# A change to a kernel

A Trainium2 kernel in raw Bass. Each change is traced through the code before it is run; then its result is given, and at the end why.

## The inputs

From the reference program:

~~~python
kernel_name = 'mk_audio_tower_d2_tok_audfeat768_r4_f1310f'
~~~

The reference program's inputs, by name, type and shape:

~~~text
x: float32 [16, 512, 192]
L0_tok_w_qkv: float32 [576, 192]
L0_tok_b_qkv: float32 [576]
L0_tok_w_proj: float32 [192, 192]
L0_tok_b_proj: float32 [192]
L0_attn_qkv_w: float32 [576, 192]
L0_attn_qkv_b: float32 [576]
L0_attn_qkv_B: float32 [576, 192]
L0_attn_proj_w: float32 [192, 192]
L0_attn_proj_b: float32 [192]
L0_attn_proj_B: float32 [192, 192]
L0_ffn_ln1_g: float32 [192]
L0_ffn_ln1_b: float32 [192]
L0_ffn_qkv_w: float32 [192, 576]
L0_ffn_proj_w: float32 [192, 192]
L0_ffn_proj_b: float32 [192]
L0_ffn_ln2_g: float32 [192]
L0_ffn_ln2_b: float32 [192]
L0_ffn_gate_w: float32 [192, 8]
L0_ffn_gate_b: float32 [8]
L0_ffn_w1: float32 [8, 192, 768]
L0_ffn_b1: float32 [8, 768]
L0_ffn_w2: float32 [8, 768, 192]
L0_ffn_b2: float32 [8, 192]
L1_attn_w_qkv: float32 [576, 192]
L1_attn_w_proj: float32 [192, 192]
L1_attn_b_proj: float32 [192]
L1_ffn_w1: float32 [768, 192]
L1_ffn_b1: float32 [768]
L1_ffn_w2: float32 [192, 768]
L1_ffn_b2: float32 [192]
~~~

## The kernel

This version passes the check below. Parts that the changes do not touch are left out, as marked.

~~~python
from contextlib import ExitStack
import numpy as np
import concourse.bass as bass
from concourse import mybir
from concourse.alu_op_type import AluOpType as ALU
ACT = mybir.ActivationFunctionType
F32 = mybir.dt.float32
BF16 = mybir.dt.bfloat16
I32 = mybir.dt.int32
U8 = mybir.dt.uint8
U32 = mybir.dt.uint32
X = mybir.AxisListType.X
P = 128
B = 16
N_IN = 512
C = 192
HEADS = 12
# ... lines 18 to 23 left out
EXPERTS = 8
HIDDEN = 768
HT = HIDDEN // P
T = B * P
TG = 512
NG = T // TG
LN_EPS = 1e-5
SCALE = float(HD) ** -0.5
# ... lines 32 to 34 left out
ROUND = 12582912.0
STREAMS = 2
SHARED = {
# ... lines 38 to 97 left out
def build(nc, x, packed, w1, w2, out):
    with ExitStack() as ctx:
        def sb(name, shape, dt=F32):
            return ctx.enter_context(nc.sbuf_tensor(name, shape, dt))
        sems = {}
        def shared(name):
# ... lines 104 to 106 left out
            part, _, stage = name.partition("_")
            parts = SHARED.get(stage, ())
# ... lines 109 to 114 left out
        def sem(name):
            name = shared(name)[0]
            if name not in sems:
                sems[name] = ctx.enter_context(nc.semaphore(name))
            return sems[name]
        ps = [ctx.enter_context(nc.psum_tensor(f"ps{s}", [P, 4, 512], F32)) for s in range(STREAMS)]
        consts = sb("consts", [P, PACKED])
        def const(name):
            at, rows, cols = OFFSET[name]
            return consts[0:rows, at:at + cols]
        def chunks(name):
            return const(name).rearrange("p (c n) -> p c n", c=2)
        ident = sb("ident", [P, P])
        identb = sb("identb", [P, P], BF16)
# ... lines 129 to 134 stand in the diff
        ARENA = 9984
        FFW_AT = STREAMS * ARENA
        FEAT_AT = FFW_AT + HT * T // 2
        X3_AT = FEAT_AT + 2 * T
        XQ_AT = X3_AT + B * C
        big = sb("big", [P, XQ_AT + T])
        arena = big[:, 0:FFW_AT].rearrange("p (s n) -> p s n", s=STREAMS)
        featT = big[0:HC, FEAT_AT:X3_AT].rearrange("p (c n) -> p c n", c=2)
# ... lines 143 to 167 left out
        def f_take(n, rows=P):
# ... lines 169 to 187 left out
        def tk_take(n, rows=P):
# ... lines 189 to 237 left out
        TILES = 2 * T // P + EXPERTS - 1
        ROW = 2 * C
# ... lines 240 to 242 left out
        EARLY = tuple(range(EXPERTS - 1, 2, -1))
        LATE = (2, 1, 0)
# ... lines 245 to 248 left out
        def e_up(e, k):
            return e_all[:, e, k * HIDDEN:(k + 1) * HIDDEN]
        def e_down(e):
            return e_all[:, e, CHUNKS * HIDDEN:W_ROW].rearrange("p (m z) -> p m z", m=HT)
        def stage_set(at, down_at, up_from):
            parts = [big[:, at + k * HIDDEN:at + (k + 1) * HIDDEN] for k in range(2)] + [up_from]
            return parts, down_at.rearrange("p (m n) -> p m n", m=HT)
        w_stage = [stage_set(XQ_AT, consts[:, HIDDEN:HIDDEN + HT * C], consts[:, 0:HIDDEN]),
                   stage_set(X3_AT, big[:, 4352:4352 + HT * C], big[:, X3_AT + 2 * HIDDEN:X3_AT + 3 * HIDDEN]),
                   stage_set(X3_AT, big[:, X3_AT + 3 * HIDDEN:X3_AT + 3 * HIDDEN + HT * C],
                             big[:, X3_AT + 2 * HIDDEN:X3_AT + 3 * HIDDEN])]
        IN_TOK = 3
        lists_at = XQ_AT + 2 * HIDDEN
        def lists(at, words):
            return big[:, lists_at + at:lists_at + at + words]
# ... lines 264 to 270 stand in the diff
        placed = temp(256, 256).rearrange("p (k b e) -> p k b e", k=2, b=B)
        places = temp(512, 128).rearrange("p (b e) -> p b e", b=B)
        place_f = temp(640, 32).rearrange("p (k b) -> p k b", k=2)
        place_i = temp(672, 32).bitcast(I32).rearrange("p (k b) -> p k b", k=2)
        tile_sums = [temp(704 + 12 * k, 12) for k in range(4)]
        upto = temp(256, TILES * EXPERTS).rearrange("p (i e) -> p i e", i=TILES)
        tile_f = temp(752, TILES)
        tile_e = temp(792, TILES).bitcast(I32)
        b1_parts = temp(832, P)[0:EXPERTS * HT, :].bitcast(BF16).rearrange("p (k n) -> p k n", k=2)
        row_parts = consts[:, 3072:3072 + B * ROW // 2].bitcast(BF16).rearrange("p (b n) -> p b n", b=B)
        e_he = [big[:, k * HIDDEN:(k + 1) * HIDDEN] for k in range(2)]
        e_hi, e_lo = ([big[:, 1536 + part * HIDDEN + k * HIDDEN // 2:1536 + part * HIDDEN + (k + 1) * HIDDEN // 2].bitcast(
            BF16) for k in range(2)] for part in range(2))
        e_x = [big[:, 3072 + 256 * k:3072 + 256 * k + 192].bitcast(BF16) for k in range(2)]
        e_xe = [big[:, 3264 + 256 * k:3264 + 256 * k + 64].bitcast(BF16) for k in range(2)]
# ... lines 286 to 302 stand in the diff
        def stores(k):
            return (TILES - k + 3) // 4
        L1_GROUPS = B // 2
# ... lines 306 to 322 left out
        def l1_take(n, rows=P):
# ... lines 324 to 375 left out
        def _(sp):
            pw_at = {name: OFFSET[name][0] for name in ("tok_pw", "at_pw", "ff_pw")}
            def load_consts(lo, hi, done):
                sp.dma_start(consts[:, lo:hi], packed[:, lo:hi]).then_inc(sem(done), 16)
            def load_spread(name, done):
# ... lines 381 to 385 left out
                sp.dma_start(spread(name)[HD:HD + 1, 0:C], packed[0:1, at + 2 * C:at + 3 * C]).then_inc(sem(done), 16)
            def load_qkv(name, done):
                at = OFFSET[name][0]
                for to, of, n in QKV_ORDER:
                    src = packed[:, at:at + 6 * C].rearrange("p (c n) -> p c n", c=2)[:, :, of:of + n]
                    sp.dma_start(f_weights(name)[:, :, to:to + n], src).then_inc(sem(done), 16)
            load_qkv("tok_w", "tok_consts_loaded")
            load_consts(OFFSET["tok_b"][0], pw_at["tok_pw"], "tok_consts_loaded")
            def load_x(n):
                if n >= 2:
                    sp.wait_ge(sem("tk_piece"), PIECES * (n - 1))
                sp.dma_start(tk_x[n % 2][0:HC], x[n]).then_inc(sem(f"tk_x{n % 2}"), 16)
            load_x(0)
            load_x(1)
            sp.wait_ge(sem("pw_zero"), 3)
            load_spread("tok_pw", "tk_pw")
            load_qkv("at_w", "consts_loaded")
            load_consts(OFFSET["at_b"][0], pw_at["at_pw"], "consts_loaded")
            load_qkv("ff_w", "consts_loaded")
# ... lines 405 to 413 stand in the diff
                sp.dma_start(a[0:HC, :], w1[e, :, 0, :]).then_inc(sem(done), 16)
                sp.dma_start(a[HC:P, :], w1[e, 0:32, 1, :]).then_inc(sem(done), 16)
                sp.dma_start(b[0:64, :], w1[e, 32:HC, 1, :]).then_inc(sem(done), 16)
                sp.dma_start(b[64:P, :], w1[e, 0:64, 0, :]).then_inc(sem(done), 16)
                sp.dma_start(c[0:32, :], w1[e, 64:HC, 0, :]).then_inc(sem(done), 16)
                sp.dma_start(c[32:P, :], w1[e, :, 1, :]).then_inc(sem(done), 16)
                sp.dma_start(down, w2[e]).then_inc(sem(done), 16)
# ... lines 421 to 423 left out
            for n, e in enumerate(EARLY):
                if 0 < n < IN_TOK:
                    sp.wait_ge(sem("w_early"), 7 * n)
                    load_expert(e, 2)
                elif n >= IN_TOK:
                    sp.wait_ge(sem("tk_proj"), B)
                    sp.wait_ge(sem("w_early"), 7 * n)
                    load_expert(e, 0)
            sp.wait_ge(sem("w_early"), 7 * len(EARLY))
            load_expert(LATE[0], 0)
            sp.wait_ge(sem("gate_xturned"), B)
            load_expert(LATE[1], 1)
            sp.wait_ge(sem("b1_parts"), 2)
            sp.dma_start(b1s.rearrange("k m n -> m k n"), b1_parts).then_inc(sem("b1_stored"), 16)
            sp.wait_ge(sem("b1_stored"), 16)
            sp.wait_ge(sem("w_zeros"), EXPERTS)
            for k in range(2):
                sp.dma_start(e_all[64 + 32 * k:65 + 32 * k, :, 4 * HIDDEN:5 * HIDDEN],
# ... lines 442 to 457 stand in the diff
                sp.wait_ge(sem("q_result_" + "dp"[g % 2]), g // 2 + 1)
                for w in range(WINDOWS):
                    sp.dma_start(out.rearrange("b (q w) c -> w q b c", w=WINDOWS)[w][:, 4 * g:4 * g + 4, :],
                                 hs[w * WQ:(w + 1) * WQ, 4 * g:4 * g + 4, :]).then_inc(sem("stored"), 16)
            sp.wait_ge(sem("stored"), 16 * WINDOWS * NG)
        flat_arena = arena[:, :, :].rearrange("p s n -> p (s n)")
        gelu_out = flat_arena[:, 0:HT * T].rearrange("p (m n) -> p m n", m=HT)
# ... lines 465 to 471 stand in the diff
        w1_s = flat_arena[:, q_end:q_end + HT * C].rearrange("p (m n) -> p m n", m=HT)
        w1_q = bf(q_end + HT * C, HT * C // 2).rearrange("p (m n) -> p m n", m=HT)
        q_end2 = q_end + HT * C + HT * C // 2
        csb = flat_arena[0:HC, q_end2:q_end2 + 2 * P].rearrange("p (c n) -> p c n", c=2)
        assert q_end2 + 2 * P <= STREAMS * ARENA
        oq = flat_arena[:, q_end:q_end + B * C].rearrange("p (b n) -> p b n", b=B)
        q_xn = big[:, 0:B * C].rearrange("p (b c) -> p b c", b=B)
# ... lines 479 to 487 left out
        def _(pool):
# ... lines 489 to 492 left out
            nc.gpsimd.memset(ident[:, :], 0.0).then_inc(sem("mask_zero"), 1)
# ... lines 494 to 500 left out
            for r in range(GROUPS):
                nc.gpsimd.affine_select(out=f_pick, in_=f_pick, compare_op=ALU.not_equal, fill=-1.0, base=-32 * r,
                                        pattern=[[-1, 4], [0, P]], channel_multiplier=1).then_inc(sem("f_ready"), 1)
                pool.wait_ge(sem("f_ready"), 9 + r)
            for m in (identb, ident):
                nc.gpsimd.affine_select(out=m[:, :], in_=m[:, :], compare_op=ALU.not_equal, fill=1.0, base=0,
                                        pattern=[[-1, P]], channel_multiplier=1).then_inc(sem("masks_ready"), 1)
            nc.gpsimd.memset(ones[:, :], 1.0).then_inc(sem("masks_ready"), 1)
            nc.gpsimd.iota(iota8[:, :], pattern=[[1, EXPERTS]], base=0, channel_multiplier=0,
                           allow_small_or_imprecise_dtypes=True).then_inc(sem("masks_ready"), 1)
            for k in range(3):
                nc.gpsimd.affine_select(out=pick[:, :, :], in_=pick[:, :, :], compare_op=ALU.not_equal, fill=1.0,
# ... lines 513 to 525 stand in the diff
                k = 2 if n < IN_TOK else 0
                parts, down = w_stage[k]
                if n == IN_TOK:
                    pool.wait_ge(sem("tk_proj"), B)
                pool.wait_ge(sem("w_stage0"), 16 * 7 * (n + 1))
                nc.gpsimd.memset(e_up(e, 4), 0.0).then_inc(sem("w_zeros"), 1)
                for k in range(3):
                    for half in range(2):
                        cols = slice(half * HIDDEN // 2, (half + 1) * HIDDEN // 2)
                        nc.gpsimd.tensor_copy(e_up(e, k)[:, cols], parts[k][:, cols]).then_inc(sem("w_hi"), 1)
                for m in range(0, HT, 2):
                    nc.gpsimd.tensor_copy(e_down(e)[:, m:m + 2, 0:C], down[:, m:m + 2, :]).then_inc(sem("w_hi"), 1)
                pool.wait_ge(sem("w_hi"), 9 * n + 9)
                pool.wait_ge(sem("w_zeros"), n + 1)
                for half in range(2):
                    cols = slice(half * HIDDEN // 2, (half + 1) * HIDDEN // 2)
                    nc.gpsimd.tensor_tensor(e_up(e, 3)[:, cols], parts[0][:, cols], e_up(e, 0)[:, cols],
                                            ALU.subtract).then_inc(sem("w_early"), 1)
                    nc.gpsimd.tensor_tensor(e_up(e, 4)[0:64, cols], parts[1][0:64, cols], e_up(e, 1)[0:64, cols],
                                            ALU.subtract).then_inc(sem("w_early"), 1)
# ... lines 546 to 565 stand in the diff
                if j >= 8:
                    pool.wait_ge(sem(f"m_taken{j % 8}"), 16 * (j // 8))
                nc.gpsimd.indirect_dma_start(
                    out=taken[j], out_offset=None, in_=ys,
                    in_offset=bass.IndirectOffsetOnAxis(ap=place_i[:, j % 2, j // 2:j // 2 + 1], axis=0)).then_inc(
                        sem(f"m_taken{j % 8}"), 16)
            pool.wait_ge(sem("moe_done"), 1)
            nc.gpsimd.memset(big[:, 14336:14336 + B * HEADS * 32], 0.0).then_inc(sem("a_zero"), 1)
            nc.gpsimd.memset(l1_vx[:, :, :, HD:HD + 1].rearrange("p b h o -> p (b h) o"), 1.0).then_inc(sem("a_ones"), 1)
            def kernel_lo(i):
                pool.wait_ge(*after("t_exp", i + 1))
                for k, part in enumerate((kernel32(i), kernel_part(i, 0))):
                    blocks = part.rearrange("p (h n) -> p h n", n=P)
                    nc.gpsimd.affine_select(out=blocks, in_=blocks, compare_op=ALU.not_equal, fill=0.0, base=0,
                                            pattern=[[0, HEADS], [-1, P]],
                                            channel_multiplier=1).then_inc(sem("t_masked"), 1)
                pool.wait_ge(*after("t_masked", 2 * i + 2))
                nc.gpsimd.tensor_tensor(kernel_part(i, 1), kernel32(i), kernel_part(i, 0),
                                        ALU.subtract).then_inc(sem("t_klo"), 1)
# ... lines 585 to 609 left out
        def act_turned_all(act, pre, dst, gain=None, bias=None):
            for t in range(0, B, 2):
                act.wait_ge(sem(f"{pre}_xturned"), t + 2)
                bank = ps[t // 8][0:HC, t % 8 // 2, :].rearrange("p (t c n) -> p c t n", t=2, c=2)
                for c in range(2):
# ... lines 615 to 617 left out
                    else:
                        last = nc.scalar.activation(to, bank[:, c], ACT.Identity, bias=bias[:, c:c + 1],
                                                    scale=gain[:, c:c + 1])
                last.then_inc(sem(f"{pre}_feat"), 1)
        @block.tensor
        def _(pe):
# ... lines 624 to 691 left out
            def tk_pv(u):
# ... lines 693 to 696 left out
                for banks in ((0, 1), (2,)):
                    pe.wait_ge(sem("tk_p"), GROUPS * u + banks[-1] + 1)
                    for w in range(WINDOWS):
                        for k in range(2):
                            for r in banks:
                                for par in range(2):
                                    v = HEADS // 2 * co + 2 * r + par
                                    at = r * TB + (2 * w + k) * P + par * WQ
                                    last = nc.tensor.matmul(
                                        out_tile(v)[:, w * WQ:(w + 1) * WQ], tk_ve[n % 2][:, 2 * w + k, head_at(v), :],
                                        f_pT[u % 2][:, at:at + WQ], start=(k == 0), stop=(k == 1),
                                        skip_group_check=True)
# ... lines 709 to 810 left out
            def f_turned_scores(u):
# ... lines 812 to 816 left out
                for slot in range(4):
# ... lines 818 to 822 left out
                    for r in range(GROUPS):
                        q, k = f_operands(u, 4 * r + slot)
                        last = nc.tensor.matmul(ps[1][:, r, cols], k, q, start=False, stop=True,
                                                skip_group_check=True)
# ... lines 827 to 852 left out
            for u in range(-1, U + 1):
# ... lines 854 to 868 left out
                if u + 1 < U:
                    f_turned_scores(u + 1)
                if piece is not None and ahead:
                    f_v_product(u + V_AHEAD)
            pe_turn_all(pe, "gate")
            pe.wait_ge(sem("gate_feat"), B // 2)
            nc.tensor.transpose(ps[0][0:EXPERTS * HT, 0, 3 * P:4 * P], const("b1"), ident[:, :]).then_inc(
                sem("b1_turned"), 1)
            for t in range(B):
                for c in range(2):
                    last = nc.tensor.matmul(ps[0][:, 0, t * EXPERTS:(t + 1) * EXPERTS],
                                            feat32[:, c, t * P:(t + 1) * P], chunks("gate_w")[:, c, :],
                                            start=(c == 0), stop=(c == 1))
            last.then_inc(sem("gate_logits"), 1)
            def turn_back(j):
                for s in range(2):
                    for c in range(2):
                        t = 2 * j + s
                        last = nc.tensor.transpose(turned_back(j)[:, s, c * HC:(c + 1) * HC],
                                                   feat32[:, c, t * P:(t + 1) * P], ident[0:HC, 0:HC])
                last.then_inc(sem("m_back"), 1)
# ... lines 890 to 918 stand in the diff
                last.then_inc(sem("m_turned"), 1)
            def m_up(i, expert):
                pe.wait_ge(sem("m_x"), i + 1)
                x = e_x[i % 2]
                sides = (x[:, 0:P], x[:, P:2 * P], x[:, 2 * P:3 * P], x[:, 0:P], e_xe[i % 2])
                for half, cols in enumerate(M_HALVES):
# ... lines 925 to 940 left out
            def m_down(i, expert):
# ... lines 942 to 944 left out
                for m in range(HT):
# ... lines 946 to 948 left out
                    cols = slice(m * P, (m + 1) * P)
                    for part, n in ((e_hi, 2 * C), (e_lo, C)):
                        last = nc.tensor.matmul(o[:, 0:n], part[i % 2][:, cols], e_at(expert, at, n),
# ... lines 952 to 959 stand in the diff
            m_turn(0)
            m_turn(1)
            experts = {}
            for i in range(-1, TILES + 1):
                if i + 1 < TILES:
                    experts[i + 1] = pe.value_load(tile_e[0:1, i + 1:i + 2], min_val=0, max_val=EXPERTS - 1)
                if 0 <= i and i + 2 < TILES:
# ... lines 967 to 973 left out
            pe.wait_ge(sem("m_y"), TILES)
# ... lines 975 to 994 left out
            def a_product(u):
# ... lines 996 to 999 left out
                for part in range(2):
# ... lines 1001 to 1007 left out
                    last.then_inc(sem("a_" + "qv"[part] + "made"), 1)
# ... lines 1009 to 1215 left out
        def _(act):
# ... lines 1217 to 1231 left out
            def tk_exp(u):
                act.wait_ge(sem("tk_t"), u + 1)
                for r in range(GROUPS):
                    nc.scalar.activation(f_pT[u % 2][:, r * TB:(r + 1) * TB], ps[1][:, r, :], ACT.Exp,
                                         scale=SCALE).then_inc(sem("tk_p"), 1)
# ... lines 1237 to 1290 left out
            def f_take_v(w):
                act.wait_ge(sem("f_vmade"), w + 1)
                nc.scalar.activation(f_ve[w % (V_AHEAD + 1)][:, :, 0:HD], f_v_out(w).rearrange("p (h d) -> p h d", d=HD),
                                     ACT.Copy).then_inc(sem("f_v"), 1)
            def f_max_out(u):
                act.wait_ge(sem("f_mturned"), u + 1)
                nc.scalar.activation(f_mT[u % 2], ps[0][0:HC, 0, 0:P // 2].bitcast(BF16),
                                     ACT.Copy).then_inc(sem("f_mT"), 1)
            def f_exp(u):
                act.wait_ge(sem("f_t"), u + 1)
                for r in range(GROUPS):
                    nc.scalar.activation(f_pT[u % 2][:, r * TB:(r + 1) * TB], ps[1][:, r, :], ACT.Exp,
                                         scale=SCALE).then_inc(sem("f_p"), 1)
# ... lines 1304 to 1331 left out
            def row_hi(j):
                act.wait_ge(sem("m_back"), j + 1)
                nc.scalar.activation(row_parts[:, 2 * j:2 * j + 2, 0:C], turned_back(j), ACT.Copy).then_inc(
                    sem("m_rows_hi"), 1)
            def late_hi(n):
                parts, down = w_stage[n % 2]
                act.wait_ge(sem(f"w_stage{n % 2}"), 16 * 7 * ((len(EARLY) + 1, 1, len(EARLY) + 2)[n]))
# ... lines 1339 to 1355 stand in the diff
                for half, cols in enumerate(M_HALVES):
                    act.wait_ge(sem("m_up"), 2 * i + half + 1)
                    nc.scalar.activation(e_he[i % 2][:, cols], m_hidden(half), ACT.Gelu).then_inc(sem("m_gelu"), 1)
            def m_hi(i):
                if i >= 2:
                    act.wait_ge(sem("m_down"), i - 1)
                for half, cols in enumerate(M_HALVES):
# ... lines 1363 to 1365 left out
                    nc.scalar.activation(e_hi[i % 2][:, cols], m_turned_hidden(half), ACT.Copy).then_inc(sem("m_hi"), 1)
# ... lines 1367 to 1383 left out
            def a_qT_out(t):
                act.wait_ge(*after("a_qturned", t + 1))
                nc.scalar.activation(qT_all[:, :, t * P:(t + 1) * P], ps[1][:, t % 4, 0:GROUPS * P].rearrange(
                    "p (g n) -> p g n", g=GROUPS), ACT.Copy).then_inc(sem("a_qT"), 1)
# ... lines 1388 to 1402 left out
            def uT(g):
                act.wait_ge(*after("t_uturned", g + 1))
                nc.scalar.activation(uT_parts.rearrange("p s n -> p (s n)"),
                                     ps[1][0:4 * HEADS, 2, 0:P].bitcast(BF16), ACT.Copy).then_inc(sem("t_uT"), 1)
# ... lines 1407 to 1449 left out
            for g in range(NG):
                for m in range(HT):
                    k = g * HT + m
                    act.wait_ge(sem("q_up"), k + 1)
                    nc.scalar.activation(gelu_out[:, m, g * TG:(g + 1) * TG], ps[k % 8 // 4][:, k % 4, :],
                                         ACT.Gelu, bias=const("q_b1")[:, m:m + 1],
                                         scale=small[:, 48 + m:49 + m]).then_inc(sem("q_gelu"), 1)
            act.wait_ge(sem("q_hscale"), 1)
            for g in range(1, NG):
                part = gelu_out[:, :, g * TG:(g + 1) * TG]
# ... lines 1460 to 1467 left out
        def _(dve):
# ... lines 1469 to 1483 left out
            def link(ins):
                chain[0] += 1
                ins.then_inc(sem("dve_chain"), 1)
                dve.wait_ge(sem("dve_chain"), chain[0])
# ... lines 1488 to 1541 left out
            def f_take_x(w):
# ... lines 1543 to 1545 left out
                scale = rstd[:, t:t + 1] if w < B else twice_rstd[:, 1, t:t + 1]
# ... lines 1547 to 1605 left out
            def f_x3(t):
                if t == 0:
                    dve.wait_ge(sem("w_early"), 7 * IN_TOK)
                nc.vector.tensor_scalar(x3[:, t, :], hs[:, t, :], meanvar[:, t, 0:1], twice_rstd[:, 0, t:t + 1],
                                        ALU.subtract, ALU.mult).then_inc(sem("f_x3"), 1)
            def f_row_max(u):
                dve.wait_ge(sem("f_s"), u + 1)
                nc.vector.tensor_reduce(f_mx[u % 2].rearrange("p (r n) -> p r n", r=GROUPS)[:, :, 0:4], ps[0][:, 0:3, :].rearrange("p b n -> p (b n)").rearrange(
                    "p (k n) -> p k n", n=P), X, ALU.max).then_inc(sem("f_max"), 1)
# ... lines 1615 to 1617 left out
            def f_residual(u):
# ... lines 1619 to 1626 left out
                if u >= B:
                    nc.vector.tensor_tensor(hs[:, t, :], hs[:, t, :], row, ALU.add).then_inc(sem("ff_sum"), 1)
# ... lines 1629 to 1653 left out
                f_between(u)
            rstd_all("n3")
            def normalize_all(pre, src):
                for t in range(B):
# ... lines 1658 to 1663 stand in the diff
                                        sem("gate_logits_kept"), 1)
            dve.wait_ge(sem("gate_logits_kept"), 1)
            dve.wait_ge(sem("ff_sum"), B)
            for t in range(B):
                ins = nc.vector.max(top8[:, t, :], logits[:, t, :])
            link(ins)
            link(nc.vector.tensor_tensor(gw[:, :, 0:1], top8[:, :, 1:2], top8[:, :, 0:1], ALU.subtract))
            nc.vector.tensor_copy(gw[:, :, 3:4], gw[:, :, 0:1]).then_inc(sem("moe_gap"), 1)
            for t in range(B):
                ins = nc.vector.max_index(idx8[:, t, :], top8[:, t, :], logits[:, t, :])
            link(ins)
            link(nc.vector.tensor_copy(gidx[:, :, :], idx8[:, :, 0:2]))
            for k in range(2):
# ... lines 1677 to 1683 stand in the diff
                                         ALU.add))
            for src, dst, by in ((0, 1, 8), (1, 2, 16), (2, 1, 32)):
                link(nc.vector.tensor_tensor(shifted(ranks[dst], 0), shifted(ranks[src], 0), shifted(ranks[src], by),
# ... lines 1687 to 1689 left out
            def row_lo(j):
                dve.wait_ge(sem("m_rows_hi"), j + 1)
                nc.vector.tensor_tensor(row_parts[:, 2 * j:2 * j + 2, C:ROW], turned_back(j),
                                        row_parts[:, 2 * j:2 * j + 2, 0:C], ALU.subtract).then_inc(sem("m_rows"), 1)
# ... lines 1694 to 1701 left out
            link(nc.vector.tensor_scalar(sums(0), ps[0][:, 0, 2 * P:2 * P + EXPERTS], 1.0 / P, 0.494, ALU.mult, ALU.add))
            link(nc.vector.tensor_scalar(sums(0), sums(0), ROUND, ROUND, ALU.add, ALU.subtract))
            for k in range(3):
                link(nc.vector.tensor_tensor(sums(k + 1), sums(k), sums(k, 1 << k), ALU.add))
            link(nc.vector.scalar_tensor_tensor(out=places, in0=sums(3, 1).unsqueeze(1).to_broadcast([P, B, EXPERTS]),
                                                scalar=float(P), in1=ps[0][:, 0, P:2 * P].rearrange("p (b e) -> p b e", b=B),
                                                op0=ALU.mult, op1=ALU.add))
# ... lines 1709 to 1714 stand in the diff
                                         iota_tiles.unsqueeze(2).to_broadcast([P, TILES, EXPERTS]), ALU.is_le))
# ... lines 1716 to 1727 stand in the diff
            link(nc.vector.tensor_tensor(gw[:, :, 1:2], gw[:, :, 1:2], gw[:, :, 2:3], ALU.mult))
            nc.vector.tensor_tensor(cw[:, :, :], chosen[:, 0], gw[:, :, 2:3].to_broadcast([P, B, EXPERTS]), ALU.mult)
# ... lines 1730 to 1753 stand in the diff
                if i >= 2:
# ... lines 1755 to 1761 stand in the diff
                for half, cols in enumerate((slice(0, 4 * P), slice(4 * P, HIDDEN))):
                    dve.wait_ge(*after("m_hi", 2 * i + half + 1))
                    nc.vector.tensor_tensor(e_lo[i % 2][:, cols], m_turned_hidden(half), e_hi[i % 2][:, cols],
                                            ALU.subtract).then_inc(sem("m_lo"), 1)
# ... lines 1766 to 1849 left out
            def rescale(g, it):
                s, x, rest, parts = l1_s[g % 4], scale_of(g, 0), scale_of(g, 1), x_parts[g % 4]
# ... lines 1852 to 2038 left out
            for g in range(NG):
                part = gelu_out[:, :, g * TG:(g + 1) * TG]
# ... lines 2041 to 2072 left out
def kernel(**inputs):
# ... lines 2074 to 2080 left out
    parts = {
# ... lines 2082 to 2110 left out
~~~

## The check

Each version is built for the chip and then run in the instruction-level simulator with its race detector on. The run must end, and the outputs must be finite and agree with the reference within bounds. A version can fail by a data race, a semaphore race, a deadlock, NaN or inf, wrong values, a read of memory that it has not written, or a refusal by the build. The simulator fills memory that was never written with NaN and refuses most reads of bytes that still belong to an earlier tile.

## Change 1, to the kernel above

~~~diff
--- before.py
+++ after.py
@@ -129,6 +129,8 @@
         ones = sb("ones", [P, P])
         pick = sb("pick", [4 * HEADS, HEADS, P], BF16)
         iota8 = sb("iota8", [P, EXPERTS])
+        iota_row = sb("iota_row", [P, P])
+        iota_p = sb("iota_p", [P, 1])
         hs = sb("hs", [P, B, C])
         logits = sb("logits", [P, B, EXPERTS])
         cw = sb("cw", [P, B, EXPERTS])
@@ -264,7 +266,7 @@
         below = lists(0, P // 2).bitcast(BF16)
         ones_b = lists(64, P // 2).bitcast(BF16)
         ranks = [lists(128 + 96 * k, 96).bitcast(BF16) for k in range(3)]
-        iota_tiles = lists(416, TILES)
+        iota_tiles = iota_row[:, 0:TILES]
         def temp(at, words):
             return consts[:, 1920 + at:1920 + at + words]
         chosen = temp(0, 256).rearrange("p (k b e) -> p k b e", k=2, b=B)
@@ -286,17 +288,28 @@
         e_row = [big[:, 3584 + 192 * k:3584 + 192 * (k + 1)].bitcast(BF16) for k in range(4)]
         e_y = [big[:, 32512 + C * k:32512 + C * (k + 1)] for k in range(4)]
         taken = [big[:, W_AT + C * k:W_AT + C * (k + 1)] for k in range(2 * B)]
-        xs = nc.dram_tensor("rows_dram", (TILES * P, ROW), BF16, kind="Internal").ap()
+        xs = nc.dram_tensor("rows_dram", (T, ROW), BF16, kind="Internal").ap()
         ys = nc.dram_tensor("results_dram", (TILES * P, C), F32, kind="Internal").ap()
         b1s = nc.dram_tensor("bias_dram", (2, EXPERTS * HT, P), BF16, kind="Internal").ap()
-        zero_row = big[:, 34560:34560 + ROW // 2].bitcast(BF16)
+        CHOICES = 2 * B
+        HOT = 8
+        slot_hot = big[:, X3_AT:X3_AT + CHOICES * P // 2].bitcast(BF16).rearrange("p (j n) -> p j n", j=CHOICES)
+        hot_words = CHOICES * TILES // 2
+        tile_hot_p = big[:, 4352:4352 + hot_words].bitcast(BF16).rearrange("p (j i) -> p j i", j=CHOICES)
+        tile_hot_t = big[:, X3_AT + 2048:X3_AT + 2048 + hot_words].bitcast(BF16).rearrange("p (j i) -> p j i", j=CHOICES)
+        place_tile, place_slot = temp(960, CHOICES), temp(992, CHOICES)
+        token_f, token_i = temp(1024, TILES), temp(1064, TILES).bitcast(I32)
+        FIRST_BIASED = 8
         M_HALVES = (slice(0, 4 * P), slice(4 * P, HIDDEN))
         def m_hidden(half):
             return ps[0][:, half, 0:(4 - 2 * half) * P]
         def m_x_out(i):
             return ps[0][:, 2 + i % 2, 0:ROW // 2].bitcast(BF16)
+        def m_bias_out(i):
+            return ps[0][:, 2 + i % 2, C:2 * C]
         def m_turned_hidden(half):
             return ps[1][:, half, 0:(4 - 2 * half) * P]
+        token_sums = ps[0][:, 0, 2 * P + 16:2 * P + 16 + 2 * TILES]
         def turned_back(j):
             bank = 1 + j % 7
             return ps[bank // 4][:, bank % 4, 0:2 * C].rearrange("p (s c) -> p s c", s=2)
@@ -405,9 +418,6 @@
             load_consts(OFFSET["ln1_g"][0], PACKED, "consts_loaded")
             load_spread("at_pw", "f_pw")
             load_spread("ff_pw", "f_pw")
-            sp.wait_ge(sem("m_zero"), 1)
-            sp.dma_start(xs.rearrange("(i p) n -> p i n", p=P),
-                         zero_row.unsqueeze(1).to_broadcast([P, TILES, ROW])).then_inc(sem("m_cleared"), 16)
             def load_expert(e, k):
                 (a, b, c), down = w_stage[k]
                 done = f"w_stage{k % 2}"
@@ -442,16 +452,11 @@
                              b1s[k:k + 1].rearrange("k (e m) n -> k e (m n)", e=EXPERTS)).then_inc(sem("b1_rows"), 16)
             sp.wait_ge(sem("w_late"), 1)
             load_expert(LATE[2], 0)
-            def load_rows(i):
-                if i >= 4:
-                    sp.wait_ge(sem("m_turned"), i - 3)
-                sp.dma_start(e_row[i % 4], xs[i * P:(i + 1) * P, :]).then_inc(sem(f"m_row{i % 4}"), 16)
-            sp.wait_ge(sem("m_sent"), 16 * 2 * B)
-            for i in range(4):
-                load_rows(i)
+            for j in range(B // 2):
+                sp.wait_ge(sem("m_rows"), j + 1)
+                sp.dma_start(xs.rearrange("(b p) n -> p b n", p=P)[:, 2 * j:2 * j + 2, :],
+                             row_parts[:, 2 * j:2 * j + 2, :]).then_inc(sem("m_kept"), 16)
             for i in range(TILES):
-                if i + 4 < TILES:
-                    load_rows(i + 4)
                 sp.wait_ge(sem("m_y"), i + 1)
                 sp.dma_start(ys[i * P:(i + 1) * P, :], e_y[i % 4]).then_inc(sem(f"m_stored{i % 4}"), 16)
             for g in range(NG):
@@ -465,7 +470,7 @@
         def bf(lo, words):
             return flat_arena[:, lo:lo + words].bitcast(BF16)
         feat32 = flat_arena[0:HC, 0:2 * T].rearrange("p (c n) -> p c n", c=2)
-        cwT = flat_arena[0:EXPERTS, 0:T]
+        cwT = big[0:EXPERTS, X3_AT:X3_AT + T]
         q_at = HT * T
         wq1T = bf(q_at, HT * P)[0:HC, :].rearrange("p (c n) -> p c n", c=2)
         q_end = q_at + HT * P + HT * C // 2
@@ -513,13 +518,14 @@
                                         base=-k, pattern=[[-4, HEADS], [0, P]],
                                         channel_multiplier=1).then_inc(sem("pick_ready"), 1)
                 pool.wait_ge(sem("pick_ready"), k + 1)
-            nc.gpsimd.memset(zero_row, 0.0).then_inc(sem("m_zero"), 1)
             nc.gpsimd.memset(ones_b, 1.0).then_inc(sem("m_lists"), 1)
             nc.gpsimd.memset(below, 1.0).then_inc(sem("m_lists"), 1)
             nc.gpsimd.memset(lists(128, 288), 0.0).then_inc(sem("m_lists"), 1)
-            nc.gpsimd.iota(iota_tiles, pattern=[[1, TILES]], base=0, channel_multiplier=0,
+            nc.gpsimd.iota(iota_row[:, :], pattern=[[1, P]], base=0, channel_multiplier=0,
                            allow_small_or_imprecise_dtypes=True).then_inc(sem("m_lists"), 1)
-            pool.wait_ge(sem("m_lists"), 4)
+            nc.gpsimd.iota(iota_p[:, :], pattern=[[0, 1]], base=0, channel_multiplier=1,
+                           allow_small_or_imprecise_dtypes=True).then_inc(sem("m_lists"), 1)
+            pool.wait_ge(sem("m_lists"), 5)
             nc.gpsimd.affine_select(out=below, in_=below, compare_op=ALU.is_gt, fill=0.0, base=0, pattern=[[1, P]],
                                     channel_multiplier=-1).then_inc(sem("m_lists"), 1)
             def split_expert(n, e):
@@ -546,20 +552,20 @@
                 for m in range(0, HT, 2):
                     nc.gpsimd.tensor_tensor(e_down(e)[:, m:m + 2, C:2 * C], down[:, m:m + 2, :],
                                             e_down(e)[:, m:m + 2, 0:C], ALU.subtract).then_inc(sem("w_early"), 1)
-            pool.wait_ge(sem("m_cleared"), 16)
             for n, e in enumerate(EARLY):
                 split_expert(n, e)
             pool.wait_ge(sem("f_out"), U)
             for e in LATE:
                 nc.gpsimd.memset(e_up(e, 4), 0.0).then_inc(sem("w_zeros"), 1)
-            pool.wait_ge(sem("m_places"), 1)
-            for t in range(B):
-                if t % 2 == 0:
-                    pool.wait_ge(sem("m_rows"), t // 2 + 1)
-                for k in range(2):
-                    nc.gpsimd.indirect_dma_start(
-                        out=xs, out_offset=bass.IndirectOffsetOnAxis(ap=place_i[:, k, t:t + 1], axis=0),
-                        in_=row_parts[:, t, :], in_offset=None).then_inc(sem("m_sent"), 16)
+            pool.wait_ge(sem("m_kept"), 16 * (B // 2))
+            pool.wait_ge(sem("m_tokens"), 1)
+            for i in range(TILES):
+                if i >= 4:
+                    pool.wait_ge(sem("m_turned"), i - 3)
+                nc.gpsimd.indirect_dma_start(
+                    out=e_row[i % 4], out_offset=None, in_=xs,
+                    in_offset=bass.IndirectOffsetOnAxis(ap=token_i[:, i:i + 1], axis=0)).then_inc(
+                        sem(f"m_row{i % 4}"), 16)
             for k in range(4):
                 pool.wait_ge(sem(f"m_stored{k}"), 16 * stores(k))
             for j in range(2 * B):
@@ -890,29 +896,34 @@
             for j in range(7):
                 turn_back(j)
             pe.wait_ge(sem("m_ranks"), 1)
-            pe.wait_ge(sem("m_lists"), 5)
+            pe.wait_ge(sem("m_lists"), 6)
             nc.tensor.matmul(ps[0][:, 0, P:2 * P], below, ranks[0][:, 64:192], start=True, stop=False)
             nc.tensor.matmul(ps[0][:, 0, P:2 * P], ones_b, ranks[2][:, 56:184], start=False, stop=True)
             nc.tensor.matmul(ps[0][:, 0, 2 * P:2 * P + EXPERTS], ones_b, ranks[2][:, 184:192], start=True,
                              stop=True).then_inc(sem("m_ranked"), 1)
             pe.wait_ge(sem("m_rows"), 1)
             turn_back(7)
+            pe.wait_ge(sem("m_hot_p"), 1)
+            for j in range(CHOICES):
+                if j % HOT == 0:
+                    pe.wait_ge(sem("m_slot_hot"), j // HOT + 2)
+                for part, hot in enumerate((tile_hot_t, tile_hot_p)):
+                    last = nc.tensor.matmul(token_sums[:, part * TILES:(part + 1) * TILES], slot_hot[:, j, :], hot[:, j, :],
+                                            start=(j == 0), stop=(j == CHOICES - 1), skip_group_check=True)
+            last.then_inc(sem("m_found"), 1)
             pe.wait_ge(sem("moe_cw"), 1)
             pe.wait_ge(sem("m_rows"), 8)
             for t in range(B):
                 last = nc.tensor.transpose(ps[1][0:EXPERTS, t // 4, (t % 4) * P:(t % 4 + 1) * P], cw[:, t, :],
                                            ident[:, :])
             last.then_inc(sem("moe_cwturned"), 1)
-            pe.wait_ge(sem("moe_cwT"), 1)
-            for t in range(B):
-                last = nc.tensor.matmul(ps[t // 8][:, t % 8 // 2, (t % 2) * C:(t % 2 + 1) * C],
-                                        cwT[:, t * P:(t + 1) * P], const("b2"), start=True, stop=True)
-                if t % 8 == 7:
-                    last.then_inc(sem("moe_bias2"), 1)
             def m_turn(i):
                 pe.wait_ge(sem(f"m_row{i % 4}"), 16 * (i // 4 + 1))
                 if i >= 2:
                     pe.wait_ge(sem("m_x"), i - 1)
+                t = i - FIRST_BIASED
+                if 0 <= t < B:
+                    nc.tensor.matmul(m_bias_out(i), cwT[:, t * P:(t + 1) * P], const("b2"), start=True, stop=True)
                 for c in range(3):
                     last = nc.tensor.transpose(m_x_out(i)[:, c * P:(c + 1) * P], e_row[i % 4][:, c * P:(c + 1) * P],
                                                identb[:, :])
@@ -952,8 +963,9 @@
                                                 start=(m == 0 and part is e_hi), stop=(m == HT - 1),
                                                 skip_group_check=True)
                 last.then_inc(sem("m_down"), 1)
-            pe.wait_ge(sem("moe_b2_added"), 2)
+            pe.wait_ge(sem("moe_cwT"), 1)
             pe.wait_ge(sem("m_tiles"), 1)
+            pe.wait_ge(sem("m_tokens"), 1)
             pe.wait_ge(sem("w_early"), 7 * len(EARLY))
             pe.wait_ge(sem("w_late"), len(LATE))
             pe.wait_ge(sem("b1_rows"), 32)
@@ -1339,17 +1351,20 @@
                 for k in range(3):
                     nc.scalar.activation(e_up(LATE[n], k), parts[k], ACT.Copy)
                 nc.scalar.activation(e_down(LATE[n])[:, :, 0:C], down, ACT.Copy).then_inc(sem("w_late_hi"), 1)
+            late_hi(0)
+            late_hi(1)
             for j in range(7):
                 row_hi(j)
             act.wait_ge(sem("moe_gap"), 1)
             nc.scalar.activation(gw[:, :, 1:2], gw[:, :, 3:4], ACT.Exp).then_inc(sem("moe_gapexp"), 1)
+            late_hi(2)
             row_hi(7)
-            late_hi(0)
+            act.wait_ge(sem("m_tile_hot"), 1)
+            act.wait_ge(sem("m_lists"), 6)
+            nc.scalar.activation(tile_hot_p, tile_hot_t, ACT.Copy, scale=iota_p[:, 0:1]).then_inc(sem("m_hot_p"), 1)
             act.wait_ge(sem("moe_cwturned"), 1)
             nc.scalar.activation(cwT, ps[1][0:EXPERTS, :, :].rearrange("p b n -> p (b n)"),
                                  ACT.Copy).then_inc(sem("moe_cwT"), 1)
-            late_hi(1)
-            late_hi(2)
             def m_gelu(i):
                 if i >= 2:
                     act.wait_ge(*after("m_hturned", 2 * (i - 1)))
@@ -1658,6 +1673,23 @@
                     nc.vector.tensor_scalar(x3[:, t, :], src[:, t, :], meanvar[:, t, 0:1], rstd[:, t:t + 1],
                                             ALU.subtract, ALU.mult).then_inc(sem(f"{pre}_xn"), 1)
             normalize_all("gate", x3)
+            def late_lo(n):
+                parts, down = w_stage[n % 2]
+                e = LATE[n]
+                dve.wait_ge(sem("w_late_hi"), n + 1)
+                dve.wait_ge(sem("w_zeros"), len(EARLY) + n + 1)
+                nc.vector.tensor_tensor(e_up(e, 3), parts[0], e_up(e, 0), ALU.subtract)
+                nc.vector.tensor_tensor(e_up(e, 4)[0:64, :], parts[1][0:64, :], e_up(e, 1)[0:64, :], ALU.subtract)
+                nc.vector.tensor_tensor(e_down(e)[:, :, C:2 * C], down, e_down(e)[:, :, 0:C], ALU.subtract).then_inc(
+                    sem("w_late"), 1)
+            dve.wait_ge(sem("b1_turned"), 1)
+            b1_rows = ps[0][0:EXPERTS * HT, 0, 3 * P:4 * P]
+            nc.vector.tensor_copy(b1_parts[:, 0, :], b1_rows).then_inc(sem("b1_parts"), 1)
+            dve.wait_ge(sem("b1_parts"), 1)
+            nc.vector.tensor_tensor(b1_parts[:, 1, :], b1_rows, b1_parts[:, 0, :], ALU.subtract).then_inc(
+                sem("b1_parts"), 1)
+            late_lo(0)
+            late_lo(1)
             dve.wait_ge(sem("gate_logits"), 1)
             nc.vector.tensor_tensor(logits[:, :, :], ps[0][:, 0, 0:B * EXPERTS].rearrange("p (b e) -> p b e", b=B),
                                     const("gate_b").unsqueeze(1).to_broadcast([P, B, EXPERTS]), ALU.add).then_inc(
@@ -1677,7 +1709,7 @@
                 ins = nc.vector.tensor_tensor(chosen[:, k], iota8[:, :].unsqueeze(1).to_broadcast([P, B, EXPERTS]),
                                               gidx[:, :, k:k + 1].to_broadcast([P, B, EXPERTS]), ALU.is_equal)
             link(ins)
-            dve.wait_ge(sem("m_lists"), 5)
+            dve.wait_ge(sem("m_lists"), 6)
             def shifted(v, by):
                 return v[:, 64 - by:192 - by]
             link(nc.vector.tensor_tensor(shifted(ranks[0], 0).rearrange("p (b e) -> p b e", b=B), chosen[:, 0], chosen[:, 1],
@@ -1709,6 +1741,26 @@
             link(nc.vector.tensor_tensor(placed, chosen, places.unsqueeze(1).to_broadcast([P, 2, B, EXPERTS]), ALU.mult))
             link(nc.vector.tensor_reduce(place_f, placed, X, ALU.add))
             nc.vector.tensor_copy(place_i, place_f).then_inc(sem("m_places"), 1)
+            flat_place = place_f.rearrange("p k b -> p (k b)")
+            link(nc.vector.tensor_scalar(place_tile, flat_place, 1.0 / P, -63.5 / P, ALU.mult, ALU.add))
+            link(nc.vector.tensor_scalar(place_tile, place_tile, ROUND, ROUND, ALU.add, ALU.subtract))
+            link(nc.vector.scalar_tensor_tensor(out=place_slot, in0=place_tile, scalar=-float(P), in1=flat_place,
+                                                op0=ALU.mult, op1=ALU.add))
+            nc.vector.tensor_tensor(tile_hot_t, iota_tiles.unsqueeze(1).to_broadcast([P, CHOICES, TILES]),
+                                    place_tile.unsqueeze(2).to_broadcast([P, CHOICES, TILES]), ALU.is_equal).then_inc(
+                                        sem("m_tile_hot"), 1)
+            for j in range(0, CHOICES, HOT):
+                nc.vector.tensor_tensor(slot_hot[:, j:j + HOT, :], iota_row[:, :].unsqueeze(1).to_broadcast([P, HOT, P]),
+                                        place_slot[:, j:j + HOT].unsqueeze(2).to_broadcast([P, HOT, P]),
+                                        ALU.is_equal).then_inc(sem("m_slot_hot"), 1)
+                if j == 0:
+                    dve.wait_ge(sem("m_hot_p"), 1)
+                    for k in range(2):
+                        last = nc.vector.scalar_tensor_tensor(
+                            out=tile_hot_t[:, k * B:(k + 1) * B, :], in0=tile_hot_t[:, k * B:(k + 1) * B, :],
+                            scalar=float(P), in1=iota_row[:, 0:B].unsqueeze(2).to_broadcast([P, B, TILES]),
+                            op0=ALU.mult, op1=ALU.mult)
+                    last.then_inc(sem("m_slot_hot"), 1)
             for j in range(4, 8):
                 row_lo(j)
             link(nc.vector.tensor_tensor(upto, sums(3).unsqueeze(1).to_broadcast([P, TILES, EXPERTS]),
@@ -1716,12 +1768,6 @@
             link(nc.vector.tensor_reduce(tile_f, upto, X, ALU.add))
             link(nc.vector.tensor_scalar(tile_f, tile_f, float(EXPERTS - 1), None, ALU.min))
             nc.vector.tensor_copy(tile_e, tile_f).then_inc(sem("m_tiles"), 1)
-            dve.wait_ge(sem("b1_turned"), 1)
-            b1_rows = ps[0][0:EXPERTS * HT, 0, 3 * P:4 * P]
-            nc.vector.tensor_copy(b1_parts[:, 0, :], b1_rows).then_inc(sem("b1_parts"), 1)
-            dve.wait_ge(sem("b1_parts"), 1)
-            nc.vector.tensor_tensor(b1_parts[:, 1, :], b1_rows, b1_parts[:, 0, :], ALU.subtract).then_inc(
-                sem("b1_parts"), 1)
             dve.wait_ge(sem("moe_gapexp"), 1)
             link(nc.vector.tensor_scalar(gw[:, :, 2:3], gw[:, :, 1:2], 1.0, None, ALU.add))
             link(nc.vector.reciprocal(gw[:, :, 2:3], gw[:, :, 2:3]))
@@ -1730,24 +1776,11 @@
             link(nc.vector.tensor_tensor(logits[:, :, :], chosen[:, 1], gw[:, :, 1:2].to_broadcast([P, B, EXPERTS]),
                                          ALU.mult))
             nc.vector.tensor_tensor(cw[:, :, :], cw[:, :, :], logits[:, :, :], ALU.add).then_inc(sem("moe_cw"), 1)
-            def late_lo(n):
-                parts, down = w_stage[n % 2]
-                e = LATE[n]
-                dve.wait_ge(sem("w_late_hi"), n + 1)
-                dve.wait_ge(sem("w_zeros"), len(EARLY) + n + 1)
-                nc.vector.tensor_tensor(e_up(e, 3), parts[0], e_up(e, 0), ALU.subtract)
-                nc.vector.tensor_tensor(e_up(e, 4)[0:64, :], parts[1][0:64, :], e_up(e, 1)[0:64, :], ALU.subtract)
-                nc.vector.tensor_tensor(e_down(e)[:, :, C:2 * C], down, e_down(e)[:, :, 0:C], ALU.subtract).then_inc(
-                    sem("w_late"), 1)
-            late_lo(0)
-            for half in range(2):
-                dve.wait_ge(sem("moe_bias2"), half + 1)
-                rows = hs[:, half * 8:(half + 1) * 8, :].rearrange("p (b t) c -> p b (t c)", t=2)
-                nc.vector.tensor_tensor(rows, rows, ps[half][:, :, 0:2 * C], ALU.add).then_inc(
-                    sem("moe_b2_added"), 1)
+            dve.wait_ge(sem("m_found"), 1)
+            link(nc.vector.tensor_reduce(token_f, token_sums.rearrange("p (k i) -> p i k", k=2), X, ALU.add))
+            nc.vector.tensor_copy(token_i, token_f).then_inc(sem("m_tokens"), 1)
             for k in range(2):
                 nc.vector.memset(e_xe[k][64:P, :], 1.0)
-            late_lo(1)
             late_lo(2)
             def m_x(i):
                 dve.wait_ge(sem("m_turned"), i + 1)
@@ -1755,7 +1788,11 @@
                     dve.wait_ge(sem("m_up"), 2 * (i - 1))
                 rows = m_x_out(i)
                 nc.vector.tensor_copy(e_x[i % 2], rows)
-                nc.vector.tensor_copy(e_xe[i % 2][0:64, :], rows[0:64, P:2 * P]).then_inc(sem("m_x"), 1)
+                last = nc.vector.tensor_copy(e_xe[i % 2][0:64, :], rows[0:64, P:2 * P])
+                t = i - FIRST_BIASED
+                if 0 <= t < B:
+                    last = nc.vector.tensor_tensor(hs[:, t, :], hs[:, t, :], m_bias_out(i), ALU.add)
+                last.then_inc(sem("m_x"), 1)
             def m_lo(i):
                 if i >= 2:
                     dve.wait_ge(sem("m_down"), i - 1)
~~~

### Trace

1. Hunks in order.
 - New `iota_row` [P,P] and `iota_p` [P,1]. `iota_tiles` becomes a view of `iota_row`.
 - `xs` shrinks to T rows. `zero_row` goes. New `slot_hot`, `tile_hot_p`, `tile_hot_t`, `place_tile`, `place_slot`, `token_f`, `token_i`, `m_bias_out`, `token_sums` (`ps[0]` bank 0).
 - SP: the `m_cleared` store goes. `load_rows` is replaced by eight stores of `row_parts` (`m_kept`).
 - `cwT` moves to X3_AT.
 - Pool: `m_lists` now ends at 6. The scatter becomes a gather into `e_row`, gated by `m_kept` and `m_tokens`.
 - PE: 64 one-hot matmuls (`m_found`). The bias matmul moves into `m_turn`.
 - ACT: `late_hi(0)` and `late_hi(1)` move up, and `tile_hot_p` is added.
 - DVE: `late_lo(0)`, `late_lo(1)` and the `b1_parts` split move before the logits read. Token search is added. The bias add moves into `m_x`.

2. Addresses. TILES = 39, FFW_AT = 19968, FEAT_AT = 26112, X3_AT = 30208, XQ_AT = 33280, and `big` has 35328 columns. `slot_hot` is 30208..32256, `tile_hot_t` is 32256..32880, `tile_hot_p` is 4352..4976. Stage 1 holds 30208..32512 and 4352..5504. Do the hot arrays overwrite stage 1 too soon? `late_lo(1)` waits `w_late_hi` 2 and stands before all of them on DVE, with DVE's own `link` waits in between. ACT writes `tile_hot_p` only after `m_tile_hot`, which DVE raises later still. Ordered.

3. `cwT` (30208..32256, partitions 0-7) lies over `slot_hot`. ACT writes it after `moe_cwturned`, raised by a transpose that PE issues after the 64 matmuls. The PSUM page of the Trainium skill says that matmuls start and complete in program order, so those reads are over. `e_y` (32512..33280) overlaps `tile_hot_t`, but it holds expert results, and the tile loop stands behind `m_tokens`. No conflict.

4. `e_row` is 3584..4352 and overlaps `feat32` (0..4096). The gather waits `m_kept` 128, meaning all eight stores, so `m_rows` was 8 and `turn_back(7)` had finished. Each store waits `m_rows` j+1. Slot reuse: i = 4 waits `m_turned` 1, i = 38 waits 35. PE waits `m_row0` 16 for i = 0 and `m_row2` 160 for i = 38. Counts agree. An unused slot yields token 0, inside the 2048 rows.

5. Scratch: `place_tile` 2880..2912, `place_slot` 2912..2944, `token_f` 2944..2983, `token_i` 2984..3023 of `consts`. `b1_parts` ends at 2880 and `row_parts` starts at 3072, so they are disjoint. The constant offsets are left out, so whether something live sits in that gap is not shown. The two new SBUF tensors hold 516 bytes a partition; the total cannot be formed.

6. Token arithmetic. For place 128q+r, `place_tile` rounds q+(r-63.5)/128 to q, and the slot is r. `tile_hot_p` carries p ≤ 127 and `tile_hot_t` carries 128b ≤ 1920 = 15·2^7; bf16 holds both exactly. `m_slot_hot`: the j = 0 block gives 1, the scaled `tile_hot_t` gives 2, the next blocks 3, 4, 5. PE waits 2, 3, 4, 5. ACT has read `tile_hot_t` before DVE scales it (`m_hot_p`).

7. Written bits of `token_sums`. At j = 0 part 0 runs with `start=True`, then part 1 does too, in the same bank. By the PSUM page, the second start clears part 0's bits, so part 0 at j = 1 overwrites its j = 0 term. Does that lose a number? Part 0 is `tile_hot_t`, and for j = 0 its scale is `iota_row[:, 0]` = 0, so the lost term is exactly zero. Part 1 keeps its bits. The value survives.

8. Bias. `m_bias_out(i)` is words 192..384 of bank 2+i%2; `m_x_out(i)` is words 0..192. Tiles 8..23 give t = 0..15. `m_x` is raised after the `hs` add, and `m_turn(i)` waits `m_x` i-1 before reusing the bank. Correct.

9. Deadlock. SP waits `b1_parts` 2, `w_zeros` 8, then `w_late` 1. DVE reaches `b1_parts` after `b1_turned`, and `late_lo(0)` needs stage 0, loaded earlier. `late_lo(1)` needs the stage 1 load, which waits only `gate_xturned`. ACT's `late_hi(2)` needs LATE[2], loaded after `w_late` 1. `row_hi(7)` needs `turn_back(7)`, which waits `m_rows` 1. No cycle in the printed lines. The `SHARED` semaphore table is left out.

10. Early `late_hi` writes into `e_all`: ACT comes here after the gate features, whose transposes PE issues after its f loop. Stage reads wait on `w_stage`. The definition of `e_all` is left out.

11. The moved `b1` split. PE does `nc.tensor.transpose(ps[0][0:EXPERTS * HT, 0, 3 * P:4 * P], ...)` with `b1_turned`, and with no wait goes on to 32 matmuls into `ps[0][:, 0, t * EXPERTS:(t + 1) * EXPERTS]`, raising `gate_logits` only on the last. DVE now does `dve.wait_ge(sem("b1_turned"), 1)` and reads `b1_rows = ps[0][0:48, 0, 384:512]` twice, in `tensor_copy` and the subtract. It waits `gate_logits` only after `late_lo(1)`. Is there any edge between those reads and the logits matmuls? PE's only waits nearby are `gate_feat` before the transpose and later `m_ranks`, so none.

12. Columns differ (384..512 against 0..128), but the bank is the same, bank 0 of `ps[0]`, and partitions 0-47 fall in quadrants 0 and 1, which the matmuls also write. The PSUM page says that a TensorE write with a VectorE read in one bank × quadrant is `PSUM_COLLISION`, disjoint columns included. Before the change DVE read these rows after `m_tiles`, hence after `gate_logits` and `m_ranked`, while PE's next bank 0 writes stood behind `moe_cwT`, itself behind DVE's `moe_cw`. The move took away that order.

13. Remaining bank 0 use: the `token_sums` read follows `m_found`, and PE's following transposes go to `ps[1]`. Bank 0 is next written behind `m_tokens`. Clean. `tile_hot_p` uses `ACT.Copy` with a [P,1] scale; the ScalarE page allows scale as a per-partition pointer.

14. Weighing: the gather, the index arithmetic and the memory reuse hold up in the printed lines. The one fault found is the unordered bank 0 access between DVE's `b1` split and PE's logits matmuls. It is present on every run, since both start from `b1_turned`. Values would stay right if it went unnoticed, so the doubt is whether the detector works by bank. The forecast is a race reported as a PSUM bank conflict.

Verdict before the run: it fails with a data race (chance of passing: 17 in 100).

### Result

The version failed with a data race.

~~~text
PsumBankConflict: PSUM bank conflict (core 0): DVE READ(ps0) and the earlier PE WRITE(ps0) both use PSUM bank 0, partitions 0-31, and nothing orders them: the earlier instruction is PE instruction #3915 and engine DVE is only synchronized with PE instructions through #3905.
Prior Instruction I-5816 :  PE Matmult out=[dt.float32@ps0_set+32:[[2048, 128], [1, 8]]] in=[dt.float32@consts_set+6352:[[11222, 96], [1, 8]], dt.float32@big_set+2560:[[35328, 96], [1, 128]]] start_tensor_calc=False stop_tensor_calc=True tile_size=(128, 128) tile_position=(0, 0) 
Current Instruction I-21727 : DVE TensorCopy wait:S[b1_turned]>=1 out=[dt.bfloat16@consts_set+5504:[[22444, 48], [1, 128]]] in=[dt.float32@ps0_set+384:[[2048, 48], [1, 128]]]  update:S[b1_parts]++1
~~~

## Trying a fix

Steps 11 and 12 found this fault. PE #3905 is the `b1` transpose; #3915 is ten instructions later, the t = 4, c = 1 logits matmul (`ps0_set+32`, `big_set+2560`). DVE's `tensor_copy` at `ps0_set+384` needs the `gate_logits` edge, which also covers the subtract.

~~~diff
--- before.py
+++ after.py
@@ -1684,4 +1684,5 @@
                     sem("w_late"), 1)
             dve.wait_ge(sem("b1_turned"), 1)
+            dve.wait_ge(sem("gate_logits"), 1)
             b1_rows = ps[0][0:EXPERTS * HT, 0, 3 * P:4 * P]
             nc.vector.tensor_copy(b1_parts[:, 0, :], b1_rows).then_inc(sem("b1_parts"), 1)
~~~

`gate_logits` comes from the last logits matmul, so both DVE reads follow every PE write of that group. PE next writes bank 0 behind `m_ranks`, which DVE raises later than the split. PE needs only gate transposes and `gate_feat` to reach `gate_logits`, nothing from the split or `late_lo`, so no cycle appears. The counts and memory stay. What remains is a second fault in left-out lines, such as aliases of `e_all` or of the scratch columns, that this early stop hid. Chance of passing: 77 in 100.

The patched version passed the check.

The pass confirms that the `gate_logits` wait closes the reported conflict and that no second fault was hidden in the simulator; the patched version was not run on a chip. The patch cures the fault. It gives up the overlap of the split, `late_lo(0)` and `late_lo(1)` with the logits matmuls, since DVE's queue is in order. Placing the split after the existing `gate_logits` wait would leave the two `late_lo` calls ahead of it.

## Why change 1 failed

The deciding rule comes from the PSUM page of the Trainium skill: a TensorE write and a VectorE read conflict by bank and quadrant, even on disjoint columns. In the passing kernel the split stood after `m_tiles`, so after `gate_logits`, and PE's next bank 0 writes waited for `moe_cwT`, behind DVE's later `moe_cw`.

A chip would be harmed when the accesses overlap (not run): the page gives status 1004 and mostly wrong data for the colliding read.

The trace in hindsight. The forecast before the change was right. Steps 11 and 12 decided it, with the reported bank, engines and missing edge. Step 9, "waits only `gate_xturned`", is false: SP's in-order queue also passes `w_early` 7 × 5 = 35 before that load; the finding of no cycle is unaffected. Step 14, "Values would stay right if it went unnoticed", is false for a chip: by the PSUM page colliding reads mostly return wrong data. The result settles step 14's doubt, since the checker works by bank. Step 5's gap in `consts`, step 9's `SHARED` table and step 10's `e_all` rested on left-out lines; the patched version's pass shows no fault there in the simulator.

To carry over. When a PSUM access is moved ahead of a wait, list every access by another engine, reads included, that the remaining waits do not order against it, and compare them by bank and quadrant, not by column. When a wait is added to restore the order, check that its producer does not depend on work queued behind it, and that the next writer of the bank still comes after the read.
